# A change to a kernel

A Trainium2 kernel in raw Bass. Each change is traced through the code before it is run; then its result is given, and at the end why.

## The inputs

From the reference program:

~~~python
kernel_name = 'mk_conv_seq_d2_conv_nchw1024_r2_ce673d'
~~~

The reference program's inputs, by name, type and shape:

~~~text
x: float32 [32, 512, 14, 14]
L0_conv_w1: float32 [128, 512, 1, 1]
L0_conv_b1: float32 [128]
L0_conv_g1: float32 [128]
L0_conv_be1: float32 [128]
L0_conv_w2: float32 [128, 128, 3, 3]
L0_conv_b2: float32 [128]
L0_conv_g2: float32 [128]
L0_conv_be2: float32 [128]
L0_conv_w3: float32 [512, 128, 1, 1]
L0_conv_b3: float32 [512]
L0_conv_g3: float32 [512]
L0_conv_be3: float32 [512]
L0_conv_residual_scale: float32 [1]
L1_conv_w1: float32 [128, 512, 1, 1]
L1_conv_w2: float32 [128, 128, 3, 3]
L1_conv_w3: float32 [512, 128, 1, 1]
L1_conv_bias1b: float32 [1]
L1_conv_bias2a: float32 [1]
L1_conv_bias2b: float32 [1]
L1_conv_bias3a: float32 [1]
L1_conv_bias3b: float32 [1]
L1_conv_rscale: float32 [1]
L1_conv_rbias: float32 [1]
~~~

## The kernel

This version passes the check below. Parts that the changes do not touch are left out, as marked.

~~~python
from contextlib import ExitStack
import concourse.bass as bass
from concourse import mybir
F32 = mybir.dt.float32
F32R = mybir.dt.float32r
BF16 = mybir.dt.bfloat16
ALU = mybir.AluOpType
ACT = mybir.ActivationFunctionType
AXIS = mybir.AxisListType
P = 128
IMAGES, CHANNELS, H, W = 32, 512, 14, 14
CT = CHANNELS // P
QI = 4
Q = IMAGES // QI
U = 2 * Q
RW = QI * W
HALF = H // 2
N = HALF * RW
NQ = 2 * N
TAPS = 9
U3 = 12
WT = CT + TAPS + CT
BANK = 512
BANKS = 8
EPS = 1e-5
TINY = 1e-30
COUNT = float(IMAGES * H * W)
XQ = 4
XS = 4
CHUNKS = Q * NQ // P
BATCHES = -(-CHUNKS // 4)
B1, G1, BE1, B2, G2, BE2, B3, G3, BE3, NPAR = 0, 1, 2, 3, 4, 5, 6, 10, 14, 18
RES_SCALE, RSCALE, RBIAS, BIAS1B, BIAS2A, BIAS2B, BIAS3A, BIAS3B, NSC = 0, 1, 2, 3, 4, 5, 6, 7, 8
def build(nc, x_in, w0_in, w1_in, par_in, scal_in, out):
    with ExitStack() as ctx:
        at = -(-nc.sbuf_base // 32) * 32
        def region(size):
            nonlocal at
            start = at
            at += size
            return start
        XB = 4 * CT * N
        x_at = region(U * XB)
        y_at = region(4 * Q * NQ)
        work_at = region(56896)
        wa_at = region(2 * 4 * CT * P)
# ... lines 47 to 50 left out
        assert at <= nc.sbuf_usable_end, (at, nc.sbuf_usable_end)
        def place(name, shape, dtype, offset):
            return nc.alloc_sbuf_tensor_at(name, shape, dtype, offset=offset)
        x = place("x", [P, U, CT, N], F32, x_at)
# ... lines 55 to 58 left out
        VB = 4 * 4 * N
        VK = ("vf", "vh")
        v0f, v0l, v0h = ([place(f"{n}0_{b}", [P, 4, N], d, work_at + (2 * b + k) * VB) for b in range(2)]
                         for n, d, k in (("vf", F32, 0), ("vl", F32R, 0), ("vh", F32R, 1)))
        PB = 4 * 2 * (HALF + 1) * RW
        a1p = [place(f"a1p_{b}", [P, 2, (HALF + 1) * RW], F32, work_at + 4 * VB + b * PB) for b in range(2)]
        raw1_at = work_at + 4 * VB + 2 * PB
        raw1 = place("raw1", [P, WT, P], F32, raw1_at)
        us1 = place("us1", [P, 2, 3 * P], F32, raw1_at + 4 * WT * P)
        raw3_at = raw1_at + 4 * (WT + 6) * P
        raw3 = place("raw3", [P, CT, P], F32, raw3_at)
        ident = place("ident", [P, P], F32, raw3_at + 4 * CT * P)
        squares = place("squares", [P, NQ], F32, raw3_at + 4 * (CT + 3) * P)
        assert raw3_at + 4 * (CT + 3) * P + 4 * NQ <= work_at + 56896
        at3 = [place(f"at3_{b}", [P, 4, 2 * P], F32R, work_at + b * 4 * 8 * P) for b in range(3)]
        hh = place("hh", [P, P], F32, raw3_at + 4 * (CT + 1) * P)
        smat = place("smat", [P, P], F32, raw3_at + 4 * (CT + 2) * P)
        z = place("z", [P, CT * P], F32, work_at + 3 * 4 * 8 * P)
        xh = place("xh", [P, CT, NQ], F32R, work_at)
        xl = place("xl", [P, CT, NQ], F32R, work_at + 2 * XB)
        t1p = a1p[0]
        v_at = work_at + 4 * XB + PB
        v_places = (v_at, y_at)
        vf, vl, vh = ([place(f"{n}1_{b}", [P, 4, N], d, v_places[b] + k * VB) for b in range(2)]
                      for n, d, k in (("vf", F32, 0), ("vl", F32R, 0), ("vh", F32R, 1)))
        t2_at = v_at + 2 * VB
        t2f = place("t2f", [P, NQ], F32, t2_at)
        t2h = place("t2h", [P, NQ], F32R, t2_at + 4 * NQ)
        t2l = place("t2l", [P, NQ], F32R, t2_at + 8 * NQ)
        a2h = place("a2h", [P, NQ], F32R, t2_at + 12 * NQ)
        a2l = place("a2l", [P, NQ], F32R, t2_at + 16 * NQ)
        assert t2_at + 20 * NQ <= work_at + 56896 and raw3_at + 4 * (CT + 3) * P <= t2_at + 12 * NQ
        def halves(name, n, offset):
            return (place(name + "h", [P, n, P], F32R, offset), place(name + "l", [P, n, P], F32R, offset + 4 * n * P))
# ... lines 93 to 95 left out
        us0 = place("us0", [P, 2, 3 * P], F32, wu_at + 4 * (U3 + 6) * P)
        def small(name, *shape, dtype=F32):
            nonlocal small_at
            n = 1
            for d in shape:
                n *= d
            t = place(name, [P, *shape], dtype, small_at)
            small_at += 32 * -(-4 * n // 32)
            return t
        par, scal = small("par", NPAR), small("scal", NSC)
        stats = small("stats", U, 6)
        sum2s, square2s = small("sum2s", U), small("square2s", Q + 1)
        total2, mean2 = small("total2", 2), small("mean2", 2)
        mv = small("mv", 2)
        scale1, shift1, scale2, shift2 = (small(n, 1) for n in ("scale1", "shift1", "scale2", "shift2"))
        scale3, shift3 = small("scale3", CT), small("shift3", CT)
        g3s, be3s = small("g3s", CT), small("be3s", CT)
        one = small("one", 1)
        var_eps, std, r0, vrr, gr, mean_off = (small(n, CT) for n in ("var_eps", "std", "r0", "vrr", "gr", "mean_off"))
        mean3, square3 = small("mean3", CT), small("square3", CT)
        asum, amean = small("asum", Q + 1), small("amean", 1)
        half_g = small("half_g", 2 + CT)
        sp = small("sp", 8)
        bias_t1, bias_t2, bias_y = small("bias_t1", 1), small("bias_t2", 1), small("bias_y", 1)
        warm = place("warm", [P, N], BF16, small_at)
        small_at += 2 * N
        assert small_at <= at
        ps = ctx.enter_context(nc.psum_tensor("ps", [P, BANKS, BANK], F32))
        def sem(name):
            return ctx.enter_context(nc.semaphore(name))
        par_loaded, w0_loaded, w0u_loaded, w03_loaded, w1_loaded = (
            sem(n) for n in ("par_loaded", "w0_loaded", "w0u_loaded", "w03_loaded", "w1_loaded"))
        x0_loaded = [sem(f"x0_loaded{c}") for c in range(CT)]
        x_loaded = [sem(f"x_loaded{i}") for i in range(XQ)]
        out_stored = sem("out_stored")
        one_ready, half_ready, warm_ready, ident_ready, pad_ready = (
            sem(n) for n in ("one_ready", "half_ready", "warm_ready", "ident_ready", "pad_ready"))
        dve_done, pool_done = sem("dve_done"), sem("pool_done")
        w1h_ready, w1l_ready, us0_ready, u0h_ready, u0l_ready = (
            sem(n) for n in ("w1h_ready", "w1l_ready", "us0_ready", "u0h_ready", "u0l_ready"))
        wch_ready, wcl_ready, wdh_ready, wah_ready, wb_ready = (
            sem(n) for n in ("wch_ready", "wcl_ready", "wdh_ready", "wah_ready", "wb_ready"))
        x0h_ready, x0l_ready, x1h_ready, x1l_ready, x15h_ready, x15l_ready = (
            sem(n) for n in ("x0h_ready", "x0l_ready", "x1h_ready", "x1l_ready", "x15h_ready", "x15l_ready"))
        xh0_ready, xl0_ready, conv1_done, y1_ready, stats_done = (
            sem(n) for n in ("xh0_ready", "xl0_ready", "conv1_done", "y1_ready", "stats_done"))
        var_ready, std_ready, bn_ready, mean_ready = (sem(n) for n in ("var_ready", "std_ready", "bn_ready", "mean_ready"))
        a1_ready, v0_ready, v0h_ready, v0l_ready, conv2_done = (
            sem(n) for n in ("a1_ready", "v0_ready", "v0h_ready", "v0l_ready", "conv2_done"))
        y2a_ready, y2b_ready, y2e_ready, y2_ready, square_ready = (
            sem(n) for n in ("y2a_ready", "y2b_ready", "y2e_ready", "y2_ready", "square_ready"))
        sp_ready, sp_exp, sp_log = sem("sp_ready"), sem("sp_exp"), sem("sp_log")
        a2_act, affine_done, a2_dve, asum_ready = (sem(n) for n in ("a2_act", "affine_done", "a2_dve", "asum_ready"))
        turned, th_ready, tl_ready, moments_done = (sem(n) for n in ("turned", "th_ready", "tl_ready", "moments_done"))
        hh_ready, smat_ready, t_done, z_ready, q_done, m3_done = (
            sem(n) for n in ("hh_ready", "smat_ready", "t_done", "z_ready", "q_done", "m3_done"))
        a2h_ready, a2l_ready, a_done, s_ready, x1_ready = (
            sem(n) for n in ("a2h_ready", "a2l_ready", "a_done", "s_ready", "x1_ready"))
        xh_ready, xl_ready, b_done, t1_ready, v_ready = (
            sem(n) for n in ("xh_ready", "xl_ready", "b_done", "t1_ready", "v_ready"))
        vh_ready, vl_ready, m_done, ta_ready, tb_ready = (
            sem(n) for n in ("vh_ready", "vl_ready", "m_done", "ta_ready", "tb_ready"))
        t2_ready, t2h_ready, t2l_ready, d_done, sum_ready, y_ready = (
            sem(n) for n in ("t2_ready", "t2h_ready", "t2l_ready", "d_done", "sum_ready", "y_ready"))
        block = ctx.enter_context(nc.Block())
        def y_unit(u):
            return y[:, u // 2, (u % 2) * N:(u % 2 + 1) * N]
        def x_quad(q, c):
            return x[:, 2 * q:2 * q + 2, c, :]
        def flat(ap):
            return ap.rearrange("p a b -> p (a b)")
        def pair(ap):
            return ap.rearrange("p (k n) -> p k n", k=2)
        def padded(buf):
            return buf[:, :, :]
        def even_odd(buf):
            return buf[:, 0, 0:N], buf[:, 1, RW:RW + N]
        def into_padded(buf):
            start = flat(buf[:, :, :])
            step = (HALF + 1) * RW + RW
            return bass.AP(tensor=start.tensor, offset=start.offset, ap=[list(start.ap[0]), [step, 2], [1, N]])
        POOL_RELU = (1, 3, 5)
        ACT_RELU = tuple(q for q in range(Q) if q not in POOL_RELU)
        def quads_of(batch):
            return min((4 * batch + 4) * P - 1, CHUNKS * P - 1) // NQ + 1
        def chunks(batch):
            return range(4 * batch, min(4 * batch + 4, CHUNKS))
        SY, SZ, SX, SW = 0, 2, 4, 6
        def slot_m(q, k):
            return (SY if q % 2 else SX) + k if k < 2 else SW + k - 2
        def slot_a(q, c):
            if q < 2:
                return (SY, SZ, SX, SW)[c]
            if q == 2:
                return (SZ, SW)[c % 2]
            return SY if q % 2 else SX
        def slot_b(q):
            return SY if q % 2 or q == 0 else SX
        def slot_d(q, c):
            return {Q - 4: (SZ, SX, SZ, SX), Q - 3: (SZ, SY, SZ, SX), Q - 2: (SZ, SX, SY, SW), Q - 1: (SZ, SX, SY, SW)}.get(q, (SZ,) * CT)[c]
        def halves_a(q):
            return (t2h, t2l) if q in (1, 3) else (a2h, a2l)
        def halves_t2(q):
            return (a2h, a2l) if q in (Q - 3, Q - 1) else (t2h, t2l)
        @block.sync
        def _(sync):
            def load_x(u):
                sync.dma_start(x[:, u, :, :], x_in[:, u, :, :]).then_inc(x_loaded[u % XQ], 16)
            sync.dma_start(raw[:, 0:CT], w0_in[:, 0:CT]).then_inc(w0_loaded, 16)
            for c in (0, 2):
                sync.dma_start(x[:, 0, c, :], x_in[:, 0, c, :]).then_inc(x0_loaded[c], 16)
            for u in range(1, XQ):
                load_x(u)
            sync.dma_start(raw[:, CT:CT + TAPS], w0_in[:, CT:CT + TAPS]).then_inc(w0u_loaded, 16)
            for c in range(CT):
                sync.wait_ge(x0_loaded[c], 16)
            load_x(XQ)
            for u in range(XQ + 1, U):
                sync.wait_ge(x_loaded[u % XQ], 16 * ((u - 1) // XQ if u % XQ == 0 else u // XQ))
                load_x(u)
            sync.wait_ge(xl0_ready, U - 3)
            sync.wait_ge(conv1_done, U)
            sync.dma_start(raw3[:, :, :], w0_in[:, CT + TAPS:WT]).then_inc(w03_loaded, 16)
            sync.dma_start(raw1[:, :, :], w1_in).then_inc(w1_loaded, 16)
            for q in range(Q - 2):
                sync.wait_ge(y_ready, 2 * q + 2)
                sync.dma_start(out[:, 2 * q:2 * q + 2, :, :], x[:, 2 * q:2 * q + 2, :, :]).then_inc(out_stored, 16)
            for c in range(2 * CT - 1):
                q = Q - 2 + c // CT
                sync.wait_ge(y_ready, 2 * (Q - 2) + c + 1)
                sync.dma_start(out[:, 2 * q:2 * q + 2, c % CT, :], x_quad(q, c % CT)).then_inc(out_stored, 16)
            for k in range(2):
                sync.wait_ge(y_ready, 2 * (Q - 2) + 2 * CT + k)
                sync.dma_start(out[:, U - 2 + k, CT - 1, :], x[:, U - 2 + k, CT - 1, :]).then_inc(out_stored, 16)
            sync.wait_ge(out_stored, 16 * (Q - 2 + 2 * CT + 1))
        @block.gpsimd
        def _(pool):
            steps = [0]
            def chain(instruction):
                steps[0] += 1
                instruction.then_inc(pool_done, 1)
                pool.wait_ge(pool_done, steps[0])
            def split_low(low, full, high):
                return nc.gpsimd.tensor_tensor(low, full, high.bitcast(F32), ALU.subtract)
# ... lines 240 to 244 left out
            nc.gpsimd.affine_select(ident[:, :], ident[:, :], [[-1, P]], ALU.is_equal, 0.0, base=0, channel_multiplier=1).then_inc(ident_ready, 1)
            pool.wait_ge(bn_ready, 2)
            pool.wait_ge(y2_ready, Q)
            for q in POOL_RELU:
                nc.gpsimd.tensor_scalar(y[:, q, :], y[:, q, :], scale2[:, 0:1], shift2[:, 0:1], ALU.mult, ALU.add).then_inc(affine_done, 1)
            pool.wait_ge(wch_ready, 1)
            split_low(wc[1][:, :, :], raw3[:, :, :], wc[0][:, :, :]).then_inc(wcl_ready, 1)
            pool.wait_ge(wah_ready, 1)
            split_low(wa1[1][:, :, :], raw1[:, 0:CT, :], wa1[0][:, :, :]).then_inc(wb_ready, 1)
# ... lines 254 to 263 left out
            nc.gpsimd.tensor_tensor(wu1[1][:, 6:12, :].rearrange("p b n -> p (b n)"), flat(us1[:, :, :]),
                                    wu1[0][:, 6:12, :].rearrange("p b n -> p (b n)").bitcast(F32), ALU.subtract).then_inc(wb_ready, 1)
            pool.wait_ge(wdh_ready, 1)
            split_low(wd[1][:, :, :], raw1[:, CT + TAPS:WT, :], wd[0][:, :, :]).then_inc(wb_ready, 1)
        @block.scalar
        def _(act):
            for c in (1, 3):
                act.dma_start(x[:, 0, c, :], x_in[:, 0, c, :]).then_inc(x0_loaded[c], 16)
            act.dma_start(par[:, :], par_in).then_inc(par_loaded, 16)
            act.dma_start(scal[:, :], scal_in.rearrange("(a n) -> a n", a=1).to_broadcast([P, NSC])).then_inc(par_loaded, 16)
            act.wait_ge(one_ready, 1)
            nc.scalar.activation(std[:, 0:1], one[:, 0:1], ACT.Sqrt)
            act.wait_ge(w0_loaded, 16)
            nc.scalar.activation(wa0[0][:, :, :], raw[:, 0:CT], ACT.Copy).then_inc(w1h_ready, 1)
            def split_high(u):
                act.wait_ge(x_loaded[u % XQ], 16 * (u // XQ if u % XQ == 0 else u // XQ + 1))
                if u >= XS:
                    act.wait_ge(conv1_done, u - XS + 1)
                nc.scalar.activation(xs0[u % XS][0][:, :, :], x[:, u, :, :], ACT.Copy).then_inc(xh0_ready, 1)
            def evacuate1(u):
                act.wait_ge(conv1_done, u + 1)
                nc.scalar.activation(y_unit(u), ps[:, u % XS, 0:N], ACT.Copy).then_inc(y1_ready, 1)
# ... lines 286 to 291 left out
            for u in range(2, U - 1):
                split_high(u)
                evacuate1(u - 2)
                if u == 4:
                    act.wait_ge(us0_ready, 3)
                    nc.scalar.activation(wu0[0][:, 0:6, :].rearrange("p (a b) n -> p a b n", a=2),
                                         raw[:, CT:CT + TAPS, :].rearrange("p (a b) n -> p a b n", a=3)[:, 0:3:2], ACT.Copy).then_inc(u0h_ready, 1)
                    nc.scalar.activation(flat(wu0[0][:, 6:12, :]), flat(us0[:, :, :]), ACT.Copy).then_inc(u0h_ready, 1)
            act.wait_ge(x_loaded[XQ - 1], 16 * (U // XQ))
            act.wait_ge(conv1_done, U - XS)
# ... lines 302 to 305 left out
            def square_root(n, w=1):
                act.wait_ge(var_ready, n)
                nc.scalar.activation(std[:, 0:w], var_eps[:, 0:w], ACT.Sqrt).then_inc(std_ready, 1)
# ... lines 309 to 312 left out
            def normalise1(q):
                if q >= 2:
                    act.wait_ge(v0_ready, 2 * (q - 1))
                nc.scalar.activation(into_padded(a1p[q % 2]), pair(y[:, q, :]), ACT.Relu,
                                     bias=shift1[:, 0:1], scale=scale1[:, 0:1]).then_inc(a1_ready, 1)
            def v0_high(q, k):
                act.wait_ge(v0_ready, 2 * q + k + 1)
                part = slice(2 * k, 2 * k + 2)
                nc.scalar.activation(v0h[q % 2][:, part, :], v0f[q % 2][:, part, :], ACT.Copy).then_inc(v0h_ready, 1)
            def evacuate2(q):
                act.wait_ge(conv2_done, 4 * q + 2)
                bank = 4 * (q % 2)
                nc.scalar.activation(y[:, q, N:NQ], ps[:, bank, 0:N], ACT.Copy, scale=-1.0)
                nc.scalar.activation(y[:, q, 0:N], ps[:, bank + 1, 0:N], ACT.Copy).then_inc(y2a_ready, 1)
            def square2(q):
                act.wait_ge(y2_ready, q + 1)
                if q > 0:
                    act.wait_ge(square_ready, q)
                nc.scalar.activation(squares[:, :], y[:, q, :], ACT.Square, accum_out=square2s[:, q:q + 1]).then_inc(square_ready, 1)
            def square2_last(k):
                act.wait_ge(*((y2e_ready, Q) if k == 0 else (y2_ready, Q)))
                act.wait_ge(square_ready, Q - 1)
                part = slice(k * N, k * N + N)
                nc.scalar.activation(squares[:, part], y[:, Q - 1, part], ACT.Square, accum_out=square2s[:, Q - 1 + k:Q + k]).then_inc(square_ready, 1)
            act.wait_ge(pad_ready, 2)
            normalise1(0)
# ... lines 339 to 341 left out
            for q in range(Q):
# ... lines 343 to 358 left out
                if q == 4:
                    act.wait_ge(w03_loaded, 16)
                    nc.scalar.activation(wc[0][:, :, :], raw3[:, :, :], ACT.Copy).then_inc(wch_ready, 1)
                if q == 5:
                    act.wait_ge(w1_loaded, 16)
                    nc.scalar.activation(wd[0][:, :, :], raw1[:, CT + TAPS:WT, :], ACT.Copy).then_inc(wdh_ready, 1)
                if q == 6:
# ... lines 366 to 368 left out
            square_root(2)
            act.wait_ge(bn_ready, 2)
            act.wait_ge(y2_ready, Q)
            FIRST = 4 * P
            def normalise2_first():
                for k, part in enumerate((slice(0, FIRST), slice(FIRST, NQ))):
                    nc.scalar.activation(y[:, 0, part], y[:, 0, part], ACT.Relu, bias=shift2[:, 0:1], scale=scale2[:, 0:1],
                                         accum_out=asum[:, k * Q:k * Q + 1]).then_inc(a2_act, 1)
            def normalise2(q):
                nc.scalar.activation(y[:, q, :], y[:, q, :], ACT.Relu, bias=shift2[:, 0:1], scale=scale2[:, 0:1],
                                     accum_out=asum[:, q:q + 1]).then_inc(a2_act, 1)
            def turned_high(i):
                act.wait_ge(turned, i + 1)
                if i >= 3:
                    act.wait_ge(moments_done, i - 2)
                k = len(chunks(i))
                nc.scalar.activation(at3[i % 3][:, 0:k, 0:P], ps[:, i % 4, 0:k * P].rearrange("p (k n) -> p k n", k=k), ACT.Copy).then_inc(th_ready, 1)
# ... lines 386 to 389 left out
                if i == 1:
                    normalise2(ACT_RELU[2])
                if i == 4:
                    normalise2(ACT_RELU[3])
                if i == 7:
                    normalise2(ACT_RELU[4])
            def high_a2(q):
                if q in POOL_RELU:
                    act.wait_ge(a2_dve, POOL_RELU.index(q) + 1)
                else:
                    act.wait_ge(a2_act, ACT_RELU.index(q) + 2)
                if q == 1:
                    act.wait_ge(z_ready, 1)
                    act.wait_ge(m3_done, 1)
                    act.wait_ge(wcl_ready, 1)
                if q >= 2:
                    act.wait_ge(a_done, CT * (q - 1) if q < 5 else CT * q)
                nc.scalar.activation(halves_a(q)[0][:, :], y[:, q, :], ACT.Copy).then_inc(a2h_ready, 1)
            act.wait_ge(moments_done, BATCHES)
            nc.scalar.activation(hh[:, :], ps[:, 4, 0:P], ACT.Copy).then_inc(hh_ready, 1)
            high_a2(0)
            square_root(3, CT)
            high_a2(1)
            act.wait_ge(bn_ready, 3)
            def relu1(q, c):
                act.wait_ge(s_ready, CT * q + c + 1)
                nc.scalar.activation(x_quad(q, c), x_quad(q, c), ACT.Relu, bias=shift3[:, c:c + 1]).then_inc(x1_ready, 1)
            def high_x(q, k):
                act.wait_ge(x1_ready, CT * q + 2 * k + 2)
                if q > 0:
                    act.wait_ge(b_done, CT * (q - 1) + 2 * k + 2)
                part = slice(2 * k, 2 * k + 2)
                nc.scalar.activation(xh[:, part, :].rearrange("p c (u n) -> p c u n", u=2),
                                     x[:, 2 * q:2 * q + 2, part, :].rearrange("p u c n -> p c u n"), ACT.Copy).then_inc(xh_ready, 1)
            def fill_t1(q):
                act.wait_ge(b_done, CT * q + CT)
                if q > 0:
                    act.wait_ge(v_ready, 2 * q)
                nc.scalar.activation(into_padded(t1p), ps[:, slot_b(q):slot_b(q) + 2, 0:N], ACT.Identity, bias=bias_t1[:, 0:1]).then_inc(t1_ready, 1)
            def high_v(q, k):
                act.wait_ge(v_ready, 2 * q + k + 1)
                part = slice(2 * k, 2 * k + 2)
                nc.scalar.activation(vh[q % 2][:, part, :], vf[q % 2][:, part, :], ACT.Copy).then_inc(vh_ready, 1)
            def evacuate_m(q):
                act.wait_ge(m_done, 4 * q + 2)
                if q > 0:
                    act.wait_ge(t2l_ready, q)
                nc.scalar.activation(t2f[:, N:NQ], ps[:, slot_m(q, 0), 0:N], ACT.Copy, scale=-1.0)
                nc.scalar.activation(t2f[:, 0:N], ps[:, slot_m(q, 1), 0:N], ACT.Copy).then_inc(ta_ready, 1)
# ... lines 439 to 446 left out
                nc.scalar.activation(halves_t2(q)[0][:, :], t2f[:, :], ACT.Identity, bias=bias_t2[:, 0:1]).then_inc(t2h_ready, 1)
            def finish(q, k):
                act.wait_ge(sum_ready, CT * q + CT)
                unit = x[:, 2 * q + k, :, :]
                nc.scalar.activation(unit, unit, ACT.Relu, bias=bias_y[:, 0:1]).then_inc(y_ready, 1)
            def finish_tile(q, c):
                act.wait_ge(sum_ready, CT * q + c + 1)
                nc.scalar.activation(x_quad(q, c), x_quad(q, c), ACT.Relu, bias=bias_y[:, 0:1]).then_inc(y_ready, 1)
            def finish_half(k):
                act.wait_ge(sum_ready, CT * Q + k)
                half = x[:, U - 2 + k, CT - 1, :]
                nc.scalar.activation(half, half, ACT.Relu, bias=bias_y[:, 0:1]).then_inc(y_ready, 1)
            high_a2(2)
            relu1(0, 0)
            relu1(0, 1)
            high_x(0, 0)
            relu1(0, 2)
            relu1(0, 3)
            high_x(0, 1)
            relu1(1, 0)
            relu1(1, 1)
            relu1(1, 2)
            high_x(1, 0)
            high_a2(3)
            relu1(1, 3)
            fill_t1(0)
            high_x(1, 1)
            relu1(2, 0)
            high_v(0, 0)
# ... lines 476 to 527 left out
        def _(dve):
            steps = [0]
            def chain(instruction):
                steps[0] += 1
                instruction.then_inc(dve_done, 1)
                dve.wait_ge(dve_done, steps[0])
            nc.vector.memset(warm[:, :], 0.0).then_inc(warm_ready, 1)
            nc.vector.memset(one[:, :], 1.0).then_inc(one_ready, 1)
            dve.wait_ge(w1h_ready, 1)
            nc.vector.tensor_tensor(wa0[1][:, :, :], raw[:, 0:CT], wa0[0][:, :, :].bitcast(F32), ALU.subtract).then_inc(w1l_ready, 1)
            def split_low(u):
                dve.wait_ge(xh0_ready, u - 1)
                nc.vector.tensor_tensor(xs0[u % XS][1][:, :, :], x[:, u, :, :], xs0[u % XS][0][:, :, :].bitcast(F32),
                                        ALU.subtract).then_inc(xl0_ready, 1)
            def gather1(u):
                dve.wait_ge(y1_ready, u + 1)
                nc.vector.bn_stats(stats[:, u, :], y_unit(u)).then_inc(stats_done, 1)
# ... lines 545 to 576 left out
            def scale_shift(n, w, half_gamma, beta, scale, shift):
                dve.wait_ge(std_ready, n)
                chain(nc.vector.reciprocal(r0[:, 0:w], std[:, 0:w]))
                nc.vector.tensor_tensor(gr[:, 0:w], r0[:, 0:w], half_gamma, ALU.mult)
                chain(nc.vector.tensor_tensor(vrr[:, 0:w], r0[:, 0:w], var_eps[:, 0:w], ALU.mult))
                chain(nc.vector.tensor_tensor(vrr[:, 0:w], vrr[:, 0:w], r0[:, 0:w], ALU.mult))
                chain(nc.vector.scalar_tensor_tensor(scale, vrr[:, 0:w], -3.0, gr[:, 0:w], ALU.add, ALU.mult))
                dve.wait_ge(mean_ready, n)
                chain(nc.vector.tensor_tensor(r0[:, 0:w], mean_off[:, 0:w], scale, ALU.mult))
                nc.vector.tensor_tensor(shift, beta, r0[:, 0:w], ALU.subtract).then_inc(bn_ready, 1)
                dve.wait_ge(bn_ready, n)
            def batch_norm(n, bias, half_gamma, beta, scale, shift):
                chain(nc.vector.bn_aggr(mv[:, :], stats[:, :, :].rearrange("p g s -> p (g s)")))
                nc.vector.tensor_scalar(var_eps[:, 0:1], mv[:, 1:2], EPS, None, ALU.add).then_inc(var_ready, 1)
                nc.vector.scalar_tensor_tensor(mean_off[:, 0:1], mv[:, 0:1], bias, bias, ALU.add, ALU.subtract).then_inc(mean_ready, 1)
                scale_shift(n, 1, half_gamma, beta, scale, shift)
            def col(c, w=1):
                return par[:, c:c + w]
# ... lines 595 to 598 left out
            def transform(sums, rows, k, done):
                if k == 0:
                    nc.vector.tensor_tensor(sums[:, 0:2, :], padded(rows)[:, :, 0:N], padded(rows)[:, :, RW:RW + N], ALU.subtract).then_inc(done, 1)
                else:
                    even, odd = even_odd(rows)
                    nc.vector.tensor_tensor(sums[:, 2, :], even, odd, ALU.add)
                    nc.vector.tensor_tensor(sums[:, 3, :], odd, even, ALU.subtract).then_inc(done, 1)
            def v0_sums(q):
                dve.wait_ge(a1_ready, q + 1)
                if q >= 2:
                    dve.wait_ge(conv2_done, 4 * (q - 1))
                transform(v0f[q % 2], a1p[q % 2], 0, v0_ready)
                transform(v0f[q % 2], a1p[q % 2], 1, v0_ready)
            def v0_low(q, k):
                dve.wait_ge(v0h_ready, 2 * q + k + 1)
                part = slice(2 * k, 2 * k + 2)
                nc.vector.tensor_tensor(v0l[q % 2][:, part, :], v0f[q % 2][:, part, :], v0h[q % 2][:, part, :].bitcast(F32),
                                        ALU.subtract).then_inc(v0l_ready, 1)
            def twice(ap):
                return ap.unsqueeze(1).broadcast_to([P, 2, N])
            def y2_sum(q):
                dve.wait_ge(conv2_done, 4 * q + 3)
                dve.wait_ge(y2a_ready, q + 1)
                nc.vector.scalar_tensor_tensor(pair(y[:, q, :]), twice(ps[:, 4 * (q % 2) + 2, 0:N]), 0.5, pair(y[:, q, :]),
                                               ALU.mult, ALU.add).then_inc(y2b_ready, 1)
            def y2_last(q):
                dve.wait_ge(conv2_done, 4 * q + 4)
                dve.wait_ge(y2b_ready, q + 1)
                m = ps[:, 4 * (q % 2) + 3, 0:N]
                nc.vector.scalar_tensor_tensor(y[:, q, 0:N], m, 0.5, y[:, q, 0:N], ALU.mult, ALU.add,
                                               accum_out=sum2s[:, 2 * q:2 * q + 1]).then_inc(y2e_ready, 1)
                nc.vector.scalar_tensor_tensor(y[:, q, N:NQ], m, -0.5, y[:, q, N:NQ], ALU.mult, ALU.add,
                                               accum_out=sum2s[:, 2 * q + 1:2 * q + 2]).then_inc(y2_ready, 1)
            v0_sums(0)
            v0_low(0, 0)
            v0_low(0, 1)
            s_ = scal[:, RES_SCALE:RES_SCALE + 1]
            def sc(c):
                return scal[:, c:c + 1]
# ... lines 638 to 668 left out
            nc.vector.tensor_tensor(mean2[:, 1:2], mean2[:, 0:1], mean2[:, 0:1], ALU.mult)
            nc.vector.scalar_tensor_tensor(mean_off[:, 0:1], mean2[:, 0:1], col(B2), col(B2), ALU.add, ALU.subtract).then_inc(mean_ready, 1)
            dve.wait_ge(square_ready, Q + 1)
            chain(nc.vector.reduce_sum(total2[:, 1:2], square2s[:, :], AXIS.X))
            chain(nc.vector.scalar_tensor_tensor(var_eps[:, 0:1], total2[:, 1:2], 1.0 / COUNT, mean2[:, 1:2], ALU.mult, ALU.subtract))
            nc.vector.tensor_scalar(var_eps[:, 0:1], var_eps[:, 0:1], 0.0, EPS, ALU.max, ALU.add).then_inc(var_ready, 1)
            scale_shift(2, 1, half_g[:, 1:2], col(BE2), scale2[:, :], shift2[:, :])
            def turned_low(i):
                dve.wait_ge(th_ready, i + 1)
                k = len(chunks(i))
                nc.vector.tensor_tensor(at3[i % 3][:, 0:k, P:2 * P], ps[:, i % 4, 0:k * P].rearrange("p (k n) -> p k n", k=k),
                                        at3[i % 3][:, 0:k, 0:P].bitcast(F32), ALU.subtract).then_inc(tl_ready, 1)
            def rectify2(j):
                q = POOL_RELU[j]
                dve.wait_ge(affine_done, j + 1)
                nc.vector.tensor_scalar(y[:, q, :], y[:, q, :], 0.0, 0.0, ALU.max, ALU.add, asum[:, q:q + 1]).then_inc(a2_dve, 1)
            rectify2(0)
            for i in range(BATCHES):
                turned_low(i)
                if i in (1, 4):
                    rectify2(1 + i // 4)
            dve.wait_ge(a2_act, len(ACT_RELU) + 1)
            dve.wait_ge(a2_dve, len(POOL_RELU))
            chain(nc.vector.reduce_sum(amean[:, :], asum[:, :], AXIS.X))
            nc.vector.tensor_scalar(amean[:, :], amean[:, :], 1.0 / COUNT, None, ALU.mult).then_inc(asum_ready, 1)
            dve.wait_ge(hh_ready, 1)
            nc.vector.scalar_tensor_tensor(smat[:, :], ps[:, 4, P:2 * P], 2.0, hh[:, :], ALU.mult, ALU.add).then_inc(smat_ready, 1)
            def low_a2(q):
                dve.wait_ge(a2h_ready, q + 1)
                high, low = halves_a(q)
                nc.vector.tensor_tensor(low[:, :], y[:, q, :], high[:, :].bitcast(F32), ALU.subtract).then_inc(a2l_ready, 1)
            dve.wait_ge(m3_done, 1)
            chain(nc.vector.tensor_copy(mean3[:, :], ps[:, 6, 0:CT]))
            nc.vector.tensor_tensor(square3[:, :], mean3[:, :], mean3[:, :], ALU.mult)
            chain(nc.vector.tensor_tensor(mean3[:, :], mean3[:, :], col(B3, CT), ALU.add))
            nc.vector.tensor_tensor(mean_off[:, :], mean3[:, :], col(B3, CT), ALU.subtract).then_inc(mean_ready, 1)
            dve.wait_ge(t_done, 1)
            nc.vector.tensor_tensor(z[:, :], ps[:, 5, :], flat(raw3[:, :, :]), ALU.mult).then_inc(z_ready, 1)
            low_a2(0)
            dve.wait_ge(mean_ready, 3)
            dve.wait_ge(q_done, 1)
            chain(nc.vector.scalar_tensor_tensor(var_eps[:, :], ps[:, 7, 0:CT], 1.0 / COUNT, square3[:, :], ALU.mult, ALU.subtract))
            nc.vector.tensor_scalar(var_eps[:, :], var_eps[:, :], 0.0, EPS, ALU.max, ALU.add).then_inc(var_ready, 1)
            scale_shift(3, CT, half_g[:, 2:2 + CT], be3s[:, :], scale3[:, :], shift3[:, :])
            def sum1(q, c):
                dve.wait_ge(a_done, CT * q + c + 1)
                bank = slot_a(q, c)
                nc.vector.scalar_tensor_tensor(x_quad(q, c), ps[:, bank:bank + 2, 0:N], scale3[:, c:c + 1], x_quad(q, c),
                                               ALU.mult, ALU.add).then_inc(s_ready, 1)
            def low_x(q, c):
                dve.wait_ge(xh_ready, 2 * q + c // 2 + 1)
                nc.vector.tensor_tensor(pair(xl[:, c, :]), x_quad(q, c), pair(xh[:, c, :]).bitcast(F32), ALU.subtract).then_inc(xl_ready, 1)
            def v_sums(q, k):
                if k == 0:
                    dve.wait_ge(t1_ready, q + 1)
                    if q >= 2:
                        dve.wait_ge(m_done, 4 * (q - 1))
                    if q == 0:
                        dve.wait_ge(wb_ready, 3)
                transform(vf[q % 2], t1p, k, v_ready)
            def v_low(q, k):
                dve.wait_ge(vh_ready, 2 * q + k + 1)
                part = slice(2 * k, 2 * k + 2)
                nc.vector.tensor_tensor(vl[q % 2][:, part, :], vf[q % 2][:, part, :], vh[q % 2][:, part, :].bitcast(F32),
                                        ALU.subtract).then_inc(vl_ready, 1)
            def t2_sum(q):
                dve.wait_ge(m_done, 4 * q + 3)
                dve.wait_ge(ta_ready, q + 1)
                nc.vector.scalar_tensor_tensor(pair(t2f[:, :]), twice(ps[:, SW, 0:N]), 0.5, pair(t2f[:, :]), ALU.mult, ALU.add).then_inc(tb_ready, 1)
            def t2_last(q):
                dve.wait_ge(m_done, 4 * q + 4)
                dve.wait_ge(tb_ready, q + 1)
                nc.vector.scalar_tensor_tensor(t2f[:, 0:N], ps[:, SW + 1, 0:N], 0.5, t2f[:, 0:N], ALU.mult, ALU.add)
                nc.vector.scalar_tensor_tensor(t2f[:, N:NQ], ps[:, SW + 1, 0:N], -0.5, t2f[:, N:NQ], ALU.mult, ALU.add).then_inc(t2_ready, 1)
            def low_t2(q):
                dve.wait_ge(t2h_ready, q + 1)
                high, low = halves_t2(q)
                nc.vector.scalar_tensor_tensor(low[:, :], t2f[:, :], bias_t2[:, 0:1], high[:, :].bitcast(F32), ALU.add, ALU.subtract).then_inc(t2l_ready, 1)
            def sum2(q, c):
                dve.wait_ge(d_done, CT * q + c + 1)
                bank = slot_d(q, c)
                nc.vector.scalar_tensor_tensor(x_quad(q, c), ps[:, bank:bank + 2, 0:N], scal[:, RSCALE:RSCALE + 1], x_quad(q, c),
                                               ALU.mult, ALU.add).then_inc(sum_ready, 1)
            def sum2_half(k):
                dve.wait_ge(d_done, CT * Q + k)
                half = x[:, U - 2 + k, CT - 1, :]
                nc.vector.scalar_tensor_tensor(half, ps[:, slot_d(Q - 1, CT - 1) + k, 0:N], scal[:, RSCALE:RSCALE + 1], half,
                                               ALU.mult, ALU.add).then_inc(sum_ready, 1)
            low_a2(1)
            for c in range(CT):
                sum1(0, c)
            sum1(1, 0)
            sum1(1, 1)
            low_x(0, 0)
            low_x(0, 1)
            low_a2(2)
            sum1(1, 2)
            low_x(0, 2)
            low_x(0, 3)
            sum1(1, 3)
            low_x(1, 0)
            low_x(1, 1)
# ... lines 771 to 846 left out
        def _(pe):
            def keep_warm(count, bank):
                for _ in range(count):
                    nc.tensor.matmul(ps[:, bank, 0:N], warm[:, 0:P], warm[:, :], start=True, stop=True)
            def three(bank, w, t, h, l, start, stop):
                for i, (a, v) in enumerate(((w[0], h), (w[0], l), (w[1], h))):
                    last = nc.tensor.matmul(ps[:, bank, 0:N], a[:, t, :], v, start=start and i == 0, stop=stop and i == 2)
                return last
            def by_tile(bank, split, ready, dummies=(0, 0, 0, 0)):
                for c in range(CT):
                    keep_warm(dummies[c], BANKS - 1)
                    pe.wait_ge(ready, c + 1)
                    h, l = split[0][:, c, :], split[1][:, c, :]
                    for i, (a, v) in enumerate(((wa0[0], h), (wa0[1], h), (wa0[0], l))):
                        last = nc.tensor.matmul(ps[:, bank, 0:N], a[:, c, :], v, start=c + i == 0, stop=c == CT - 1 and i == 2)
                return last
# ... lines 863 to 886 left out
            WINDOW = (1, 0, 2)
            def by_row(ap):
                return ap.rearrange("p (j w) -> p j w", w=RW)
            def window(bank, wu, k, dw, part, v, start, stop):
                a, b = max(1 - dw, 0) * QI, max(dw - 1, 0) * QI
                return nc.tensor.matmul(by_row(ps[:, bank, 0:N])[:, :, a:RW - b], wu[part][:, TILE[k] + dw, :], by_row(v[:, k, :])[:, :, b:RW - a],
                                        start=start, stop=stop)
            TILE = (3, 0, 6, 9)
            def product(bank, wu, k, h, l):
                for i, dw in enumerate(WINDOW):
                    for j, (part, v) in enumerate(((0, h), (0, l), (1, h))):
                        last = window(bank, wu, k, dw, part, v, i + j == 0, i + j == 4)
                return last
# ... lines 900 to 906 left out
            for k in range(2):
                for dw in WINDOW:
                    last = window(k, wu0, k, dw, 0, v0l[0], False, dw == WINDOW[-1])
                last.then_inc(conv2_done, 1)
            pe.wait_ge(u0l_ready, 2)
            for q in range(Q):
                for k in range(0 if q > 0 else 2, 4):
                    pe.wait_ge(v0l_ready, 2 * q + k // 2 + 1)
                    if k == 0 and q > 1:
                        pe.wait_ge(y2_ready, q - 1)
                    product(4 * (q % 2) + k, wu0, k, v0h[q % 2], v0l[q % 2]).then_inc(conv2_done, 1)
            pe.wait_ge(y2_ready, Q - 1)
            keep_warm(26, 0)
            def turn(i):
# ... lines 921 to 926 left out
                for k, j in enumerate(chunks(i)):
                    last = nc.tensor.transpose(ps[:, i % 4, k * P:(k + 1) * P], y[:, :, :].rearrange("p q n -> p (q n)")[:, j * P:(j + 1) * P], ident[:, :])
                last.then_inc(turned, 1)
            def moments(i):
                pe.wait_ge(tl_ready, i + 1)
                for k, j in enumerate(chunks(i)):
                    last = nc.tensor.matmul(ps[:, 4, 0:2 * P], at3[i % 3][:, k, 0:P], at3[i % 3][:, k, :], start=j == 0, stop=j == CHUNKS - 1)
                last.then_inc(moments_done, 1)
            pe.wait_ge(y2_ready, Q)
            pe.wait_ge(ident_ready, 1)
# ... lines 937 to 944 left out
            def conv_a(q, c):
                if c == 0:
                    pe.wait_ge(a2h_ready, q + 1)
                if q == 1:
                    pe.wait_ge(s_ready, c + 1)
                elif q == 2:
                    pe.wait_ge(s_ready, (6, 8, 9, 10)[c])
                elif q > 2:
                    if c == 0:
                        pe.wait_ge(t1_ready, q - 1)
                    else:
                        pe.wait_ge(s_ready, CT * q + c)
                tile(slot_a(q, c), wc, c, *halves_a(q), True, True, (a2l_ready, q + 1)).then_inc(a_done, 1)
            pe.wait_ge(asum_ready, 1)
            for c in range(CT):
                last = nc.tensor.matmul(ps[:, 6, c:c + 1], raw3[:, c, :], amean[:, :], start=True, stop=True)
            last.then_inc(m3_done, 1)
            keep_warm(2, SZ + 1)
            pe.wait_ge(smat_ready, 1)
            nc.tensor.matmul(ps[:, 5, :], smat[:, :], flat(raw3[:, :, :]), start=True, stop=True).then_inc(t_done, 1)
            keep_warm(8, SZ + 1)
            pe.wait_ge(z_ready, 1)
            for c in range(CT):
                last = nc.tensor.matmul(ps[:, 7, c:c + 1], z[:, c * P:(c + 1) * P], one[:, :], start=True, stop=True)
            last.then_inc(q_done, 1)
            pe.wait_ge(wcl_ready, 1)
            conv_a(0, 0)
            conv_a(0, 1)
            conv_a(0, 2)
            pe.wait_ge(var_ready, 3)
            keep_warm(2, SW)
            conv_a(0, 3)
            def conv_b(q, c):
                if q == 0 and c == 0:
                    pe.wait_ge(wb_ready, 1)
                    pe.wait_ge(s_ready, CT + 1)
                if q == 1 and c == 0:
                    pe.wait_ge(t1_ready, 1)
                if q > 1 and c == 0:
                    pe.wait_ge(ta_ready, q - 1)
                if c % 2 == 0:
                    pe.wait_ge(xh_ready, 2 * q + c // 2 + 1)
                tile(slot_b(q), wa1, c, xh[:, c, :], xl[:, c, :], c == 0, c == CT - 1, (xl_ready, CT * q + c + 1)).then_inc(b_done, 1)
            def conv_m(q, k):
# ... lines 989 to 1007 left out
                for dw in WINDOW:
                    last = window(bank, wu1, k, dw, 0, vl[q % 2], False, dw == WINDOW[-1])
                last.then_inc(m_done, 1)
            def conv_d(q, c):
                if q == 0 and c == 0:
# ... lines 1013 to 1042 left out
                if q == Q - 1 and c == CT - 1:
                    for k in range(2):
                        part = slice(k * N, k * N + N)
                        three(slot_d(q, c) + k, wd, c, high[:, part], low[:, part], True, True).then_inc(d_done, 1)
                else:
                    tile(slot_d(q, c), wd, c, high, low, True, True, (t2l_ready, q + 1)).then_inc(d_done, 1)
            for q in range(3):
                for c in range(CT):
# ... lines 1051 to 1071 left out
def kernel(x, L0_conv_w1, L0_conv_b1, L0_conv_g1, L0_conv_be1, L0_conv_w2, L0_conv_b2, L0_conv_g2, L0_conv_be2,
# ... lines 1073 to 1077 left out
    from concourse.bass_utils import run_bass_kernel_spmd
    def weights(w1, w2, w3):
        a = np.asarray(w1).reshape(P, CT, P).transpose(2, 1, 0)
        b = np.asarray(w2).reshape(P, P, TAPS).transpose(1, 2, 0)
        c = np.asarray(w3).reshape(CT, P, P).transpose(2, 0, 1)
        return np.ascontiguousarray(np.concatenate([a, b, c], axis=1))
    def columns(*vectors):
        return np.ascontiguousarray(np.concatenate([np.asarray(v).reshape(-1, P).T for v in vectors], axis=1))
    arrays = {
        "x_dram": np.ascontiguousarray(np.asarray(x).reshape(Q, QI, CT, P, HALF, 2, W).transpose(3, 0, 5, 2, 4, 6, 1)).reshape(P, U, CT, N),
        "w0_dram": weights(L0_conv_w1, L0_conv_w2, L0_conv_w3),
        "w1_dram": weights(L1_conv_w1, L1_conv_w2, L1_conv_w3),
        "par_dram": columns(L0_conv_b1, L0_conv_g1, L0_conv_be1, L0_conv_b2, L0_conv_g2, L0_conv_be2,
                            L0_conv_b3, L0_conv_g3, L0_conv_be3),
        "scal_dram": np.concatenate([np.asarray(v) for v in (
            L0_conv_residual_scale, L1_conv_rscale, L1_conv_rbias, L1_conv_bias1b, L1_conv_bias2a,
            L1_conv_bias2b, L1_conv_bias3a, L1_conv_bias3b)]),
    }
    nc = bacc.Bacc("TRN2", target_bir_lowering=False, num_devices=1)
    args = [nc.dram_tensor(n, a.shape, mybir.dt.from_np(a.dtype), kind="ExternalInput").ap() for n, a in arrays.items()]
    out = nc.dram_tensor("out_dram", (P, U, CT, N), F32, kind="ExternalOutput").ap()
    build(nc, *args, out)
    r = run_bass_kernel_spmd(nc, [arrays], core_ids=[0])
    y = r.results[0]["out_dram"].reshape(P, Q, 2, CT, HALF, W, QI).transpose(1, 6, 3, 0, 4, 2, 5)
    return np.ascontiguousarray(y).reshape(IMAGES, CHANNELS, H, W)
~~~

## The check

Each version is built for the chip and then run in the instruction-level simulator with its race detector on. The run must end, and the outputs must be finite and agree with the reference within bounds. A version can fail by a data race, a semaphore race, a deadlock, NaN or inf, wrong values, a read of memory that it has not written, or a refusal by the build. The simulator fills memory that was never written with NaN and refuses most reads of bytes that still belong to an earlier tile. The race detector takes semaphore waits and drains, with what follows from them, as order. Queue order serves between TensorE's matmuls and transposes, except in the row-tile case below; on another engine it does not order a compute instruction's write after an earlier compute instruction's read, whatever the distance. It also counts as data races, when nothing orders them, two engines on one PSUM bank and 32-partition quadrant, reads included; two matmuls from different row tiles of one tiling mode into one bank and quadrant; and two Pool instructions in which different Q7 cores both read or both write the same 16 partitions, the cores being counted from each operand's start partition. A wait on an engine's compute instruction covers its earlier compute instructions. Most reads of SBUF or PSUM bytes last written under another tensor's name are refused, padding included.

## Change 1, to the kernel above

~~~diff
--- before.py
+++ after.py
@@ -31,7 +31,7 @@
 BATCHES = -(-CHUNKS // 4)
 B1, G1, BE1, B2, G2, BE2, B3, G3, BE3, NPAR = 0, 1, 2, 3, 4, 5, 6, 10, 14, 18
 RES_SCALE, RSCALE, RBIAS, BIAS1B, BIAS2A, BIAS2B, BIAS3A, BIAS3B, NSC = 0, 1, 2, 3, 4, 5, 6, 7, 8
-def build(nc, x_in, w0_in, w1_in, par_in, scal_in, out):
+def build(nc, x_in, w0_in, w1_in, w3t_in, par_in, scal_in, out):
     with ExitStack() as ctx:
         at = -(-nc.sbuf_base // 32) * 32
         def region(size):
@@ -73,7 +73,8 @@
         at3 = [place(f"at3_{b}", [P, 4, 2 * P], F32R, work_at + b * 4 * 8 * P) for b in range(3)]
         hh = place("hh", [P, P], F32, raw3_at + 4 * (CT + 1) * P)
         smat = place("smat", [P, P], F32, raw3_at + 4 * (CT + 2) * P)
-        z = place("z", [P, CT * P], F32, work_at + 3 * 4 * 8 * P)
+        w3t = place("w3t", [P, CT, P], F32, work_at + 3 * 4 * 8 * P)
+        z = place("z", [P, CT, P], F32, work_at + 4 * 4 * 8 * P)
         xh = place("xh", [P, CT, NQ], F32R, work_at)
         xl = place("xl", [P, CT, NQ], F32R, work_at + 2 * XB)
         t1p = a1p[0]
@@ -112,7 +113,7 @@
         g3s, be3s = small("g3s", CT), small("be3s", CT)
         one = small("one", 1)
         var_eps, std, r0, vrr, gr, mean_off = (small(n, CT) for n in ("var_eps", "std", "r0", "vrr", "gr", "mean_off"))
-        mean3, square3 = small("mean3", CT), small("square3", CT)
+        mean3, square3, moment3 = small("mean3", CT), small("square3", CT), small("moment3", CT)
         asum, amean = small("asum", Q + 1), small("amean", 1)
         half_g = small("half_g", 2 + CT)
         sp = small("sp", 8)
@@ -123,8 +124,8 @@
         ps = ctx.enter_context(nc.psum_tensor("ps", [P, BANKS, BANK], F32))
         def sem(name):
             return ctx.enter_context(nc.semaphore(name))
-        par_loaded, w0_loaded, w0u_loaded, w03_loaded, w1_loaded = (
-            sem(n) for n in ("par_loaded", "w0_loaded", "w0u_loaded", "w03_loaded", "w1_loaded"))
+        par_loaded, w0_loaded, w0u_loaded, w03_loaded, w1_loaded, w3t_loaded = (
+            sem(n) for n in ("par_loaded", "w0_loaded", "w0u_loaded", "w03_loaded", "w1_loaded", "w3t_loaded"))
         x0_loaded = [sem(f"x0_loaded{c}") for c in range(CT)]
         x_loaded = [sem(f"x_loaded{i}") for i in range(XQ)]
         out_stored = sem("out_stored")
@@ -147,8 +148,8 @@
         sp_ready, sp_exp, sp_log = sem("sp_ready"), sem("sp_exp"), sem("sp_log")
         a2_act, affine_done, a2_dve, asum_ready = (sem(n) for n in ("a2_act", "affine_done", "a2_dve", "asum_ready"))
         turned, th_ready, tl_ready, moments_done = (sem(n) for n in ("turned", "th_ready", "tl_ready", "moments_done"))
-        hh_ready, smat_ready, t_done, z_ready, q_done, m3_done = (
-            sem(n) for n in ("hh_ready", "smat_ready", "t_done", "z_ready", "q_done", "m3_done"))
+        hh_ready, smat_ready, t_done, m3_done = (
+            sem(n) for n in ("hh_ready", "smat_ready", "t_done", "m3_done"))
         a2h_ready, a2l_ready, a_done, s_ready, x1_ready = (
             sem(n) for n in ("a2h_ready", "a2l_ready", "a_done", "s_ready", "x1_ready"))
         xh_ready, xl_ready, b_done, t1_ready, v_ready = (
@@ -217,6 +218,8 @@
             sync.wait_ge(conv1_done, U)
             sync.dma_start(raw3[:, :, :], w0_in[:, CT + TAPS:WT]).then_inc(w03_loaded, 16)
             sync.dma_start(raw1[:, :, :], w1_in).then_inc(w1_loaded, 16)
+            sync.wait_ge(conv2_done, 4 * Q)
+            sync.dma_start(w3t[:, :, :], w3t_in).then_inc(w3t_loaded, 16)
             for q in range(Q - 2):
                 sync.wait_ge(y_ready, 2 * q + 2)
                 sync.dma_start(out[:, 2 * q:2 * q + 2, :, :], x[:, 2 * q:2 * q + 2, :, :]).then_inc(out_stored, 16)
@@ -399,17 +402,16 @@
                 else:
                     act.wait_ge(a2_act, ACT_RELU.index(q) + 2)
                 if q == 1:
-                    act.wait_ge(z_ready, 1)
-                    act.wait_ge(m3_done, 1)
+                    act.wait_ge(t_done, 1)
                     act.wait_ge(wcl_ready, 1)
                 if q >= 2:
                     act.wait_ge(a_done, CT * (q - 1) if q < 5 else CT * q)
                 nc.scalar.activation(halves_a(q)[0][:, :], y[:, q, :], ACT.Copy).then_inc(a2h_ready, 1)
+            high_a2(0)
             act.wait_ge(moments_done, BATCHES)
             nc.scalar.activation(hh[:, :], ps[:, 4, 0:P], ACT.Copy).then_inc(hh_ready, 1)
-            high_a2(0)
+            high_a2(1)
             square_root(3, CT)
-            high_a2(1)
             act.wait_ge(bn_ready, 3)
             def relu1(q, c):
                 act.wait_ge(s_ready, CT * q + c + 1)
@@ -456,10 +458,10 @@
                 act.wait_ge(sum_ready, CT * Q + k)
                 half = x[:, U - 2 + k, CT - 1, :]
                 nc.scalar.activation(half, half, ACT.Relu, bias=bias_y[:, 0:1]).then_inc(y_ready, 1)
-            high_a2(2)
             relu1(0, 0)
             relu1(0, 1)
             high_x(0, 0)
+            high_a2(2)
             relu1(0, 2)
             relu1(0, 3)
             high_x(0, 1)
@@ -691,25 +693,36 @@
             dve.wait_ge(a2_dve, len(POOL_RELU))
             chain(nc.vector.reduce_sum(amean[:, :], asum[:, :], AXIS.X))
             nc.vector.tensor_scalar(amean[:, :], amean[:, :], 1.0 / COUNT, None, ALU.mult).then_inc(asum_ready, 1)
-            dve.wait_ge(hh_ready, 1)
-            nc.vector.scalar_tensor_tensor(smat[:, :], ps[:, 4, P:2 * P], 2.0, hh[:, :], ALU.mult, ALU.add).then_inc(smat_ready, 1)
             def low_a2(q):
                 dve.wait_ge(a2h_ready, q + 1)
                 high, low = halves_a(q)
                 nc.vector.tensor_tensor(low[:, :], y[:, q, :], high[:, :].bitcast(F32), ALU.subtract).then_inc(a2l_ready, 1)
+            low_a2(0)
+            dve.wait_ge(hh_ready, 1)
+            nc.vector.scalar_tensor_tensor(smat[:, :], ps[:, 4, P:2 * P], 2.0, hh[:, :], ALU.mult, ALU.add).then_inc(smat_ready, 1)
             dve.wait_ge(m3_done, 1)
             chain(nc.vector.tensor_copy(mean3[:, :], ps[:, 6, 0:CT]))
             nc.vector.tensor_tensor(square3[:, :], mean3[:, :], mean3[:, :], ALU.mult)
             chain(nc.vector.tensor_tensor(mean3[:, :], mean3[:, :], col(B3, CT), ALU.add))
-            nc.vector.tensor_tensor(mean_off[:, :], mean3[:, :], col(B3, CT), ALU.subtract).then_inc(mean_ready, 1)
+            chain(nc.vector.tensor_tensor(mean_off[:, :], mean3[:, :], col(B3, CT), ALU.subtract))
+            dve.wait_ge(w3t_loaded, 16)
             dve.wait_ge(t_done, 1)
-            nc.vector.tensor_tensor(z[:, :], ps[:, 5, :], flat(raw3[:, :, :]), ALU.mult).then_inc(z_ready, 1)
-            low_a2(0)
-            dve.wait_ge(mean_ready, 3)
-            dve.wait_ge(q_done, 1)
-            chain(nc.vector.scalar_tensor_tensor(var_eps[:, :], ps[:, 7, 0:CT], 1.0 / COUNT, square3[:, :], ALU.mult, ALU.subtract))
+            for c in range(CT):
+                last = nc.vector.scalar_tensor_tensor(z[:, c, :], ps[:, 7, c * P:(c + 1) * P], 1.0 / COUNT, w3t[:, c, :],
+                                                      ALU.mult, ALU.mult, accum_out=moment3[:, c:c + 1])
+            chain(last)
+            chain(nc.vector.tensor_tensor(var_eps[:, :], moment3[:, :], square3[:, :], ALU.subtract))
             nc.vector.tensor_scalar(var_eps[:, :], var_eps[:, :], 0.0, EPS, ALU.max, ALU.add).then_inc(var_ready, 1)
-            scale_shift(3, CT, half_g[:, 2:2 + CT], be3s[:, :], scale3[:, :], shift3[:, :])
+            dve.wait_ge(var_ready, 3)
+            chain(nc.vector.reciprocal(vrr[:, :], var_eps[:, :]))
+            chain(nc.vector.tensor_tensor(gr[:, :], vrr[:, :], half_g[:, 2:2 + CT], ALU.mult))
+            dve.wait_ge(std_ready, 3)
+            chain(nc.vector.tensor_tensor(r0[:, :], std[:, :], vrr[:, :], ALU.mult))
+            nc.vector.tensor_tensor(gr[:, :], gr[:, :], std[:, :], ALU.mult)
+            chain(nc.vector.tensor_tensor(vrr[:, :], r0[:, :], std[:, :], ALU.mult))
+            chain(nc.vector.scalar_tensor_tensor(scale3[:, :], vrr[:, :], -3.0, gr[:, :], ALU.add, ALU.mult))
+            chain(nc.vector.tensor_tensor(r0[:, :], mean_off[:, :], scale3[:, :], ALU.mult))
+            nc.vector.tensor_tensor(shift3[:, :], be3s[:, :], r0[:, :], ALU.subtract).then_inc(bn_ready, 1)
             def sum1(q, c):
                 dve.wait_ge(a_done, CT * q + c + 1)
                 bank = slot_a(q, c)
@@ -754,8 +767,9 @@
                 half = x[:, U - 2 + k, CT - 1, :]
                 nc.vector.scalar_tensor_tensor(half, ps[:, slot_d(Q - 1, CT - 1) + k, 0:N], scal[:, RSCALE:RSCALE + 1], half,
                                                ALU.mult, ALU.add).then_inc(sum_ready, 1)
+            sum1(0, 0)
             low_a2(1)
-            for c in range(CT):
+            for c in range(1, CT):
                 sum1(0, c)
             sum1(1, 0)
             sum1(1, 1)
@@ -961,18 +975,14 @@
             last.then_inc(m3_done, 1)
             keep_warm(2, SZ + 1)
             pe.wait_ge(smat_ready, 1)
-            nc.tensor.matmul(ps[:, 5, :], smat[:, :], flat(raw3[:, :, :]), start=True, stop=True).then_inc(t_done, 1)
-            keep_warm(8, SZ + 1)
-            pe.wait_ge(z_ready, 1)
-            for c in range(CT):
-                last = nc.tensor.matmul(ps[:, 7, c:c + 1], z[:, c * P:(c + 1) * P], one[:, :], start=True, stop=True)
-            last.then_inc(q_done, 1)
+            for c in range(CT):
+                last = nc.tensor.matmul(ps[:, 7, c * P:(c + 1) * P], raw3[:, c, :], smat[:, :], start=True, stop=True)
+            last.then_inc(t_done, 1)
             pe.wait_ge(wcl_ready, 1)
             conv_a(0, 0)
             conv_a(0, 1)
             conv_a(0, 2)
             pe.wait_ge(var_ready, 3)
-            keep_warm(2, SW)
             conv_a(0, 3)
             def conv_b(q, c):
                 if q == 0 and c == 0:
@@ -1087,6 +1097,7 @@
         "x_dram": np.ascontiguousarray(np.asarray(x).reshape(Q, QI, CT, P, HALF, 2, W).transpose(3, 0, 5, 2, 4, 6, 1)).reshape(P, U, CT, N),
         "w0_dram": weights(L0_conv_w1, L0_conv_w2, L0_conv_w3),
         "w1_dram": weights(L1_conv_w1, L1_conv_w2, L1_conv_w3),
+        "w3t_dram": np.ascontiguousarray(np.asarray(L0_conv_w3).reshape(CT, P, P).transpose(1, 0, 2)),
         "par_dram": columns(L0_conv_b1, L0_conv_g1, L0_conv_be1, L0_conv_b2, L0_conv_g2, L0_conv_be2,
                             L0_conv_b3, L0_conv_g3, L0_conv_be3),
         "scal_dram": np.concatenate([np.asarray(v) for v in (
~~~

### Trace

1. The hunks in order:
 - `build` gains `w3t_in`. `z` becomes [P, CT, P] at work+16384, and `w3t` takes work+12288.
 - `moment3` (16 bytes, padded to 32) and semaphore `w3t_loaded` are added. `z_ready` and `q_done` go.
 - Sync loads `w3t` after `conv2_done` 32.
 - ACT moves `high_a2(0)` before the `moments_done` wait and `high_a2(1)` before `square_root(3, CT)`. The gate of q == 1 becomes `t_done`. `high_a2(2)` moves behind `high_x(0, 0)`.
 - DVE moves `low_a2(0)` up, forms the third variance by accumulator from bank 7, writes the third scale/shift inline, and puts `sum1(0, 0)` before `low_a2(1)`.
 - PE writes bank 7 in four column blocks instead of bank 5. The q matmuls and two warm blocks go.
 - The host adds `w3t_dram`.

2. Addresses relative to work_at, from N=392, VB=6272, PB=3584:
 - v0h[0] is 6272..12544 and v0f/v0l[1] is 12544..18816. at3 is 0..12288.
 - w3t is 12288..14336 and z is 16384..18432.
 - raw3 is 44032..46080, ident ends at 46592, hh at 47104, smat at 47616. squares is 47616..50752.
 - t2h is 44352..47488, t2l 47488..50624, a2h 50624..53760, a2l 53760..56896.
 - xh is 0..12544 and xl is 12544..25088.

3. Does the `w3t` DMA hit live v0 data? It overlaps 256 bytes of v0h[0] and part of v0l[1]. The last PE readers are the products of q=6 and q=7. Increments are 2 before the loop, 2 in q=0 and 4 in each of q=1..7, so 32, and `y2_last(7)` also waits 4*7+4=32. Sync waits for 32. The ACT and DVE accesses precede `v0l_ready`, on which PE waited. at3 ends exactly at 12288. The DMA is ordered.

4. Is `w3t` complete and still intact when read? `dve.wait_ge(w3t_loaded, 16)` is the full increment of one DMA on its own semaphore. Later, `high_x(0, 1)` writes xh 6272..12544, crossing 12288..12544. It needs x1_ready 4, hence s_ready 4, which DVE gives after `chain(last)`. `low_x` on DVE writes over w3t and z after the same `dve_done` wait. Both close there.

5. z is written by DVE over old v0l[1] bytes. DVE has waited `t_done`, which follows every conv2 matmul in PE order. z is never read afterwards, so only its accumulator matters.

6. `high_a2(0)` earlier: a2h shares 50624..50752 with `squares`. The squares instructions increment square_ready, DVE waits Q+1 of them before var_ready 2, and ACT's `square_root(2)` waits that. The WAW is ordered. It waits `a2_act` 2, which `normalise2_first` supplies. Transposes only read y. `low_a2(0)` writes a2l, which no earlier tensor printed here occupies.

7. `high_a2(1)` writes t2h over raw3, ident, hh and part of smat. Who still reads?
 - Pool's wc split is covered by `wcl_ready`, and ACT's own wc copy precedes that through `wch_ready`.
 - PE's mean matmuls, transposes and the four new matmuls all end by `t_done`.
 - DVE's read of hh precedes `smat_ready`, on which PE waits before those matmuls.
 - The old DVE read of raw3 for z is gone, replaced by w3t. So dropping `z_ready` and `m3_done` loses nothing.
 `low_a2(1)` writes t2l over smat's tail and squares, and waits a2h_ready 2, which lies behind `t_done`.

8. Can the new ACT/DVE/PE order lock? ACT: high_a2(0), moments_done 13, hh, then t_done. DVE: all turned_low, asum_ready, low_a2(0) on a2h_ready 1, hh_ready, smat. PE: moments, asum_ready, m3, smat_ready, t_done. No wait points back. `square_root(3)` needs var_ready 3, which needs t_done, m3_done and w3t_loaded only. Sync stands at conv2_done 32 before any y_ready wait, so the load is issued. This chain runs through.

9. `sum1(0, 0)` before `low_a2(1)` waits a_done 1. `conv_a(0, 0)` needs a2h_ready 1, a2l_ready 1 and wcl_ready, none from q=1. `high_a2(2)` waits a_done 4. DVE reaches sum1(1, 1) with a_done 6, needing `low_a2(1)` (already issued) and s_ready 1 and 2. `low_x(0, 0)` needs xh_ready 1, issued by ACT after x1_ready 2. `low_a2(2)` then waits a2h_ready 3, which ACT issues right after high_x(0, 0). The printed conv_a and conv_b waits do not contradict this. The PE interleaving is partly left out.

10. PSUM banks. The new matmuls fill bank 7 in columns 0..511, each a single start/stop product. The Trainium skill's PSUM page says the start flag clears bits and not data, so earlier blocks keep their values. Bank 7's conv2 readers are behind `y2_ready` Q. DVE reads bank 6 after m3_done while PE writes 3 and 7, then bank 7 while PE writes 0..5. `conv_a(0, 3)` takes 6 and 7 behind var_ready 3, which follows both chained reads. `conv_a(0, 2)` takes bank 4 after smat_ready, which also covers ACT's hh read. No conflict is found.

11. Arithmetic. The matmul gives raw3[:, c, :].T @ smat, so partition = output channel and column = input channel. `w3t_dram` is (CT, P, P) transposed (1, 0, 2), output channel on partitions. Product and row sum give w S wᵀ per channel, scaled by 1/COUNT. smat = HH + 2HL gives the same form as before. `accum_out` with `ALU.mult` as the second op is new. `y2_last` uses the same instruction with add and needs a sum; whether mult still sums is not shown by the Trainium skill. It is a residual doubt, not a finding.

12. Scale: vrr=1/v; gr=hg/v; r0=std/v; gr=hg·std/v; vrr=std²/v; scale=(vrr−3)·gr. With r=std/v, v·r² is std²/v, so this is the earlier Newton form. std is read after std_ready 3. The unchained gr update is covered by the next chained wait. scale3 is chained before sum1; shift3 reaches ACT by bn_ready 3. mean_off is chained now, so losing mean_ready 3 costs no printed waiter.

13. Operands and build: each new DVE op has one PSUM tensor and one SBUF tensor, both fp32. The matmul is fp32 by fp32, 128 columns. `args` follows dict order x, w0, w1, w3t, par, scal, matching `build`. Semaphores drop by one. The small region grows 32 bytes; its size is left out. w3t and z lie inside work.

14. The riskiest new access is `high_a2(1)` over raw3, hh and smat, closed by `act.wait_ge(t_done, 1)` together with `wcl_ready`. Next is the w3t DMA over v0 bytes, closed by `sync.wait_ge(conv2_done, 4 * Q)`. What stays open is the accumulator's reduction under mult and the unseen size of the small region. The forecast is a pass.

Verdict before the run: it passes the check (chance of passing: 83 in 100).

### Result

The version passed the check. It also gave the right result on a Trainium2 chip.

## Why change 1 passed

A near version failed with a data race:

~~~text
RaceCondition: Single-core race (core 0)
WRITE(z_79) without proper synchronization with prior op WRITE(z_79) which is DVE instruction #177, but this WRITE is only synchronized with DVE instructions through #176.
Prior Instruction I-1145 : DVE TensorScalarPtr wait:S[t_done]>=1 out=[dt.float32@z_79_set:[[128, 128], [1, 128]], dt.float32@moment3_131_set:[[4, 128], [1, 1]]] in=[dt.float32@ps_set+3584:[[4096, 128], [1, 128]], 0.00015943877551020407, dt.float32@w3t_78_set:[[512, 128], [1, 128]]] op0=AluOpType.mult reverse0=False op1=AluOpType.mult reverse1=False apply_transpose=False is_tensor_scalar_addr=False is_scalar_tensor_tensor=True is_tensor_tensor_scan=False negate_second_output=False 
[cut]
~~~

From that version to this one:

~~~diff
--- before.py
+++ after.py
@@ -75,5 +75,5 @@
         smat = place("smat", [P, P], F32, raw3_at + 4 * (CT + 2) * P)
         w3t = place("w3t", [P, CT, P], F32, work_at + 3 * 4 * 8 * P)
-        z = place("z", [P, P], F32, work_at + 4 * 4 * 8 * P)
+        z = place("z", [P, CT, P], F32, work_at + 4 * 4 * 8 * P)
         xh = place("xh", [P, CT, NQ], F32R, work_at)
         xl = place("xl", [P, CT, NQ], F32R, work_at + 2 * XB)
@@ -709,5 +709,5 @@
             dve.wait_ge(t_done, 1)
             for c in range(CT):
-                last = nc.vector.scalar_tensor_tensor(z[:, :], ps[:, 7, c * P:(c + 1) * P], 1.0 / COUNT, w3t[:, c, :],
+                last = nc.vector.scalar_tensor_tensor(z[:, c, :], ps[:, 7, c * P:(c + 1) * P], 1.0 / COUNT, w3t[:, c, :],
                                                       ALU.mult, ALU.mult, accum_out=moment3[:, c:c + 1])
             chain(last)
~~~

The weak place is the run of four `scalar_tensor_tensor` instructions with no wait until `chain(last)`. Each stores a full product besides its `accum_out`. `z[:, c, :]` with `z` at `[P, CT, P]` gives each trip its own 512 bytes per partition. `moment3[:, c:c + 1]` likewise gives four separate columns. No two trips write the same bytes, and `chain(last)` orders all four before `moment3` is read.

The near version differs only there: `z` was `[P, P]` and every trip wrote `z[:, :]`. Its message reports WRITE(z_79) after WRITE(z_79), the later one ordered only through DVE instruction #176 while the prior is #177. The prior one reads `ps_set+3584`, bank 7 column 0, so it is trip c = 0. The later instruction is cut off and is likely trip c = 1.

The deciding rule is the message's: two DVE writes to the same bytes need a wait or an explicit drain between them, and queue order does not serve. The skill page on VectorE says that DRAIN does not make a same-engine read-after-write safe; it does not treat this write-after-write. Since `z` is never read, whether the near version would give wrong values on the chip is not run.

The trace in hindsight. No step tests the four `z` writes against each other. Step 5 comes nearest, with "only its accumulator matters", and passes over the write-after-write that separate slices avoid. Steps 3, 4, 7 and 10 do close the other real risks: the `w3t` load, the `t_done` gate and bank 7.

Step 13 is false: "each new DVE op has one PSUM tensor and one SBUF tensor". Only the four accumulating instructions do; the new `reciprocal` and `tensor_tensor` operations read SBUF alone.

Step 9 rested partly on left-out PE ordering. The pass settles the doubts of step 14: that `accum_out` sums under `ALU.mult`, since wrong variances would show in the values, and that the small region fits. The chip run also gave the right result.

To carry over. When unchained VectorE instructions in a loop use `accum_out`, check that the main output, even one never read, has its own bytes in each trip, or that a wait or an explicit drain separates the writes.
